# A change to a kernel

A Trainium2 kernel in raw Bass. Each change is traced through the code before it is run; then its result is given, and at the end why.

## The inputs

From the reference program:

~~~python
kernel_name = 'mk_adj_resnorm_d2_adj_r2_ad8b26'
_drawn_inputs = setup_inputs
def setup_inputs(seed: int=0):
    np.random.seed(seed)
    _w = jnp.asarray
    def _rec_inputs():
        import jax
        import jax.numpy as jnp
        _gk = jax.random.key(seed)
        x = -9.806e-05 + 1 * jax.random.normal(jax.random.fold_in(_gk, 1), (4096, 64), jnp.float32)
        _a = jax.random.bernoulli(jax.random.fold_in(_gk, 2), 0.000976562, (4096, 4096))
        _a = jnp.logical_or(_a, jnp.swapaxes(_a, -1, -2))
        _a = jnp.logical_or(_a, jnp.eye(4096, dtype=bool))
        adj = _a.astype(jnp.int32)
        return (x, adj)
    x, adj = _rec_inputs()
    def _L0_gnn_setup():
        import jax, jax.numpy as jnp
        import numpy as np
        ALPHA = 0.2
        NEG_BIG = -9000000000000000.0
        key = jax.random.key(seed)
        k1, k2, k3, k4, k5 = jax.random.split(key, 5)
        N, M, F_in, F_out = (4096, 4096, 64, 64)
        item_embs = jax.random.normal(k1, (N, F_in), dtype=jnp.float32)
        entity_embs = jax.random.normal(k2, (M, F_in), dtype=jnp.float32)
        adj = jax.random.randint(k3, (N, M), 0, 2, dtype=jnp.int32)
        W = jax.random.normal(k4, (F_in, F_out), dtype=jnp.float32)
        a = jax.random.normal(k5, (2 * F_out, 1), dtype=jnp.float32)
        return {'item_embs': item_embs, 'entity_embs': entity_embs, 'adj': adj, 'W': W, 'a': a}
    _L0_gnn_all = _L0_gnn_setup()
    _L0_gnn_in = {k: v for k, v in _L0_gnn_all.items() if k in ('entity_embs', 'W', 'a')}
    del _L0_gnn_all
    def _L1_gnn_setup():
        import jax, jax.numpy as jnp
        import numpy as np
        N = 6144
        IN_C = 64
        OUT_C = 64
        NEG_INF = -1000000000.0
        key = jax.random.key(seed)
        k1, k2, k3, k4 = jax.random.split(key, 4)
        x = jax.random.normal(k1, (N, IN_C), dtype=jnp.float32)
        edge_index = jax.random.randint(k2, (N, N), 0, 2, dtype=jnp.int32)
        weight_w = jax.random.normal(k3, (IN_C, OUT_C), dtype=jnp.float32) * (1.0 / np.sqrt(IN_C))
        weight_a = jax.random.normal(k4, (2 * OUT_C, 1), dtype=jnp.float32) * (1.0 / np.sqrt(OUT_C))
        bias = jnp.zeros((OUT_C,), dtype=jnp.float32)
        return {'x': x, 'edge_index': edge_index, 'weight_w': weight_w, 'weight_a': weight_a, 'bias': bias}
    _L1_gnn_all = _L1_gnn_setup()
    _L1_gnn_in = {k: v for k, v in _L1_gnn_all.items() if k in ('weight_w', 'weight_a', 'bias')}
    del _L1_gnn_all
    return {'x': x, 'adj': adj, 'L0_gnn_entity_embs': _L0_gnn_in['entity_embs'], 'L0_gnn_W': _L0_gnn_in['W'], 'L0_gnn_a': _L0_gnn_in['a'], 'L1_gnn_weight_w': _L1_gnn_in['weight_w'], 'L1_gnn_weight_a': _L1_gnn_in['weight_a'], 'L1_gnn_bias': _L1_gnn_in['bias']}
def setup_inputs(seed=0):
    import zlib
    import numpy as np
    out = dict(_drawn_inputs(seed))
    spreads = {'L1_gnn_bias': (0.0, 0.1)}
    factors = {}
    for name, (base, spread) in spreads.items():
        noise = np.random.default_rng([zlib.crc32(name.encode()), seed]).standard_normal(out[name].shape)
        drawn = base * np.exp(spread * noise) if base else spread * noise
        out[name] = jnp.asarray(drawn.astype(out[name].dtype))
    for name, factor in factors.items():
        out[name] = (out[name] * factor).astype(out[name].dtype)
    return out
~~~

## The kernel

This version passes the check below. Parts that the changes do not touch are left out, as marked.

~~~python
from contextlib import ExitStack
import concourse.bass as bass
from concourse import mybir
F32 = mybir.dt.float32
BF16 = mybir.dt.bfloat16
FP8 = mybir.dt.float8e4
I8 = mybir.dt.int8
I32 = mybir.dt.int32
ALU = mybir.AluOpType
ACT = mybir.ActivationFunctionType
AX = mybir.AxisListType
P = 128
ALPHAS = (0.2, 0.01)
LN_EPS = 1e-5
ONE_AS_INT8, HALF_AS_INT8 = 56.0, 48.0
MASK_MARGIN = 60.0
WIDTHS = ((4, 8, 8, 8, 4), (4, 8, 8, 8, 4))
SEEDS = ((29, 28, 28, 16, 24), (26, 18, 18, 10, 0))
def build(nc, x, adj, E, W0, a0, W1, a1, bias, out):
    N, F = x.shape
    F1 = F + 1
    G = 32
    JT = N // P
    chunks = [(l, sum(w[:c]), w[c]) for l, w in enumerate(WIDTHS) for c in range(len(w))]
    NCH = len(chunks)
    NC = len(WIDTHS[0])
    assert all(sum(w) == JT for w in WIDTHS)
    RT = max(max(w) for w in WIDTHS)
    CW = RT * P
    HALF = N // 2
    Q = 4
    QW = N // 2
    BY_ACT = (slice(0, 4), slice(4, 12, 2), slice(20, 28, 4))
    ACT_TILES = {rt for tiles in BY_ACT for rt in range(JT)[tiles]}
    AHEAD = 2 * (WIDTHS[0][0] + 1)
    SEED_AHEAD, NARROW_SEED_AHEAD = 2, 5
    LAG, NARROW_LAG = 2, 4
    SETUP_AT = 2
    SECOND_S_AT = 16
    SAVE_ACC, PROJECT, SAVE_O, TOTALS_W = 1, 3, 4, 5
    AFTER_WIDE = dict(reciprocal=7, elu=10, sums=13, squares=17, scores=22, rows=25)
    IN_LAST = dict(reciprocal=6, elu=9, sums=13, squares=17, scores=21, rows=23)
    IN_FIRST = dict(reciprocal=6, elu=8, sums=10, squares=13, scores=15, rows=17, maxima=19, second=21)
    IN_LAYER_1 = dict(reciprocal=7, sums=13, squares=18)
    BEHIND_FIRST = 2
    EARLY = (4, 5, 7, 8, 9, 10, 11, 12, 14, 15, 18, 19, 22, 24)
    GT = 4
    PB = 3
    ZB = 3
    AB = 3
    BANK = 512
    FIRSTS = (0, NC)
    LAST = NCH - 1
    KNOWN = JT - WIDTHS[0][-1]
    PART = WIDTHS[1][0]
    assert 2 * PART <= RT and PART // 2 * P <= 512 and max(w[0] for w in WIDTHS[1:]) == PART
    SPREAD = (NC - 2, NC - 1)
    u_scr = nc.dram_tensor("u_row_scratch", [N], BF16, kind="Internal").ap()
    s_scr = nc.dram_tensor("S_rows_scratch", [2, N], F32, kind="Internal").ap()
    with ExitStack() as ctx:
        def sb(name, shape, dt=F32):
            return ctx.enter_context(nc.sbuf_tensor(name, shape, dt))
        def sem(name):
            return ctx.enter_context(nc.semaphore(name))
# ... lines 65 to 69 left out
        PH = CW // 2 + 1
        Pm = sb("Pm", [P, 2 * PB * PH])
        VE = sb("VE", [P, JT, F])
        X = sb("X", [P, JT, F1])
        junk = sb("junk", [P, 2, QW], I8)
        D = sb("D", [P, 2, RT, P], BF16)
        identf = sb("identf", [P, P])
# ... lines 77 to 83 left out
        wbc = sb("wbc", [P, 4, F])
# ... lines 85 to 117 left out
        tanh_bias = sb("tanh_bias", [P, 1])
        acol = sb("acol", [F, 4])
        prod = Pm[:, 0:JT * F].rearrange("p (n f) -> p n f", f=F)
        spare = Pm[:, 2 * PB * PH - HALF:].bitcast(I32)
        landing_in = [H % (AB + 1) if H < 2 * WIDTHS[0][0] else (H - 2 * WIDTHS[0][0]) % AB for H in range(2 * JT)]
        def landing(H):
            return spare if landing_in[H] == AB else adj_in[:, landing_in[H], :]
        def half_before(H):
            return max((h for h in range(H) if landing_in[h] == landing_in[H]), default=-1)
        def landed(H):
            return 16 * sum(landing_in[h] == landing_in[H] for h in range(H + 1))
        columns_of_ones = Pm[:, :].rearrange("p (h c) -> p h c", c=PH)[:, :, PH - 1:PH]
        xprod = S_row[:, :, :].rearrange("p a b -> p (a b)").rearrange("p (n f) -> p n f", f=F)
        arep = tB[0:F, :, :].rearrange("p a b -> p (a b)").rearrange("p (k m) -> p k m", m=P)
        wraw = o[0:F, 0:2, 0:F]
        wT = tA[0:F, 0:2, 0:F]
        wsq = tB[:, 0:2, :]
        SUMS = PART // 2 * P + 1
        assert all(w[0] == PART and 2 * w[0] <= RT for w in WIDTHS)
        totrep = tAB[F:2 * F, RT * (F1 + F) - 2 * P:]
        zps = ctx.enter_context(nc.psum_tensor("zps", [P, ZB, CW], F32))
        acc = ctx.enter_context(nc.psum_tensor("acc", [P, 2, BANK], F32))
        w_loaded, e_loaded, x_loaded = sem("w_loaded"), sem("e_loaded"), sem("x_loaded")
        adj_landed = [sem(f"adj_landed{b}") for b in range(AB + 1)]
        S_landed = [sem("S_landed0"), sem("S_landed1")]
        u_landed = [sem(f"u_landed{c}") for c in range(NC)]
        scr_written, out_written = sem("scr_written"), sem("out_written")
        memsets, ident_done, bias_set = sem("memsets"), sem("ident_done"), sem("bias_set")
        arep_done, wT_turned, wT_saved = sem("arep_done"), sem("wT_turned"), sem("wT_saved")
        wbc_done, wbc_saved, pick_done = sem("wbc_done"), sem("wbc_saved"), sem("pick_done")
        W1p_loaded, W1p_done = sem("W1p_loaded"), sem("W1p_done")
        S_first_written, xprod_done = sem("S_first_written"), sem("xprod_done")
        S_first_landed = [sem("S_first_landed0"), sem("S_first_landed1")]
        udiag_done, uspread_done, u_saved = (
            sem(n) for n in ("udiag_done", "uspread_done", "u_saved"))
        uT_ready, uT_turned, uT_saved = (
            sem(n) for n in ("uT_ready", "uT_turned", "uT_saved"))
        ext_done, ext_turned, ext_diag_done, ext_spread, ebias_done = (
            sem(n) for n in ("ext_done", "ext_turned", "ext_diag_done", "ext_spread", "ebias_done"))
        uS_ready, uS_turned, rows_saved = sem("uS_ready"), sem("uS_turned"), sem("rows_saved")
        ones_set, totrep_saved = sem("ones_set"), sem("totrep_saved")
        totW_done, totW_saved = sem("totW_done"), sem("totW_saved")
        norm2_done, bound_done = sem("norm2_done"), sem("bound_done")
        parts_done, weights_done = sem("parts_done"), sem("weights_done")
        tanh_done, compared, max_done, D_ready = sem("tanh_done"), sem("compared"), sem("max_done"), sem("D_ready")
        turned, z_done, exp_done, pv_done = sem("turned"), sem("z_done"), sem("exp_done"), sem("pv_done")
        seed_done = sem("seed_done")
        acc_saved, proj_done, o_saved = sem("acc_saved"), sem("proj_done"), sem("o_saved")
        flag_added, rden_done, elu_in = sem("flag_added"), sem("rden_done"), sem("elu_in")
        negative_done, elu_done = sem("negative_done"), sem("elu_done")
        y_done, mean_done, sq_done, var_done = sem("y_done"), sem("mean_done"), sem("sq_done"), sem("var_done")
        rstd_done, new_done = sem("rstd_done"), sem("new_done")
        sprod_done, tprod_done = sem("sprod_done"), sem("tprod_done")
        dve_chain, pool_chain = sem("dve_chain"), sem("pool_chain")
        block = ctx.enter_context(nc.Block())
        def layer(C):
            return chunks[C][0]
        def at(what, C):
            table = IN_FIRST if C == NC else IN_LAYER_1 if layer(C) else IN_LAST if C == NC - 1 else AFTER_WIDE
            return table.get(what)
        def R(C):
            return chunks[C][2]
        def xcols(C):
            return slice(chunks[C][1], chunks[C][1] + chunks[C][2])
        def rows(C):
            return slice(chunks[C][1] * P, (chunks[C][1] + chunks[C][2]) * P)
        def written(event):
            return 32 * min(event, SPREAD[0]) + 16 * max(event - SPREAD[0], 0)
        def segments(C):
            if C == NC:
                first_spread = rows(SPREAD[0]).start
                ends = [0, first_spread // 2, first_spread, KNOWN * P, N]
            elif C == NC + 1:
                ends = [0, QW, KNOWN * P, N]
            else:
                ends = [0, QW, N]
            return [slice(a, b) for a, b in zip(ends, ends[1:])]
# ... lines 195 to 205 left out
        def narrow(C):
            return R(C) * P <= BANK
        def one_bank(user):
            return user[0] == "step" and narrow(user[1] // JT)
# ... lines 210 to 220 left out
        def buf(what, number):
            return place[what, number] // 2
        def mask_of(k):
            b = place["step", k]
            return zps[:, b // 2, b % 2 * BANK:b % 2 * BANK + R(k // JT) * P]
        def wait_buf(eng, what, number):
            for before, m in users_before[what, number]:
                eng.wait_ge({"step": exp_done, "sums": o_saved, "rows": rows_saved,
                             "totals W": totW_saved, "u": u_saved}[before],
                            {"rows": m + 2, "u": JT // GT + m - SPREAD[0] + 1}.get(before, m + 1))
# ... lines 231 to 241 left out
        def Pm_of(k, first, cols):
            return Pm[:, Pm_at[k] + first:Pm_at[k] + first + cols]
# ... lines 244 to 250 left out
        def seed_ahead(C):
            return NARROW_SEED_AHEAD if narrow(C) else SEED_AHEAD
        seeds_at, seeds_from = {}, 0
        for k in sorted(seeded_steps):
            C, J = k // JT, k % JT
# ... lines 256 to 258 left out
        def seeded(k):
            return k in seeded_steps
        def seeds(k):
            return sum(seeded(i) for i in range(k))
        def wait_v(eng, H):
            by_act = sum(h // 2 in ACT_TILES for h in range(H + 1))
            if H // 2 in ACT_TILES:
                eng.wait_ge(tanh_done, by_act)
            else:
                eng.wait_ge(compared, H + 1 - by_act)
        def wait_S(eng, C):
            if C < 2:
                eng.wait_ge(S_first_landed[C], 16)
            else:
                eng.wait_ge(S_landed[C % 2], 16 * (C // 2))
        def group_tiles(C):
            return 2 if R(C) > 4 else 1
        def diagonals_of(C):
            return C + 1 + (C > NC)
        def flags_of(C):
            return C + 1 + (C >= NC)
        def u_bank(g):
            return zps[:, g // 2 % ZB, g % 2 * BANK:(g % 2 + 1) * BANK]
        def stored(C):
            return 16 * (C - NC + 1)
        def halves_at(C, J):
            if C + 1 >= NC:
                return []
            first, end = max(AHEAD, 2 * chunks[C + 1][1]), 2 * (chunks[C + 1][1] + R(C + 1))
            return [h for h in range(first, end) if (h - first) * 27 // (end - first) == J]
        def pieces_at(C, J):
# ... lines 290 to 295 left out
            if C == NC:
                n = R(nxt)
                open_ = [(nxt, r, 0) for r in range(len(EARLY) - 2 * R(NC), n)] + [(nxt, r, 1) for r in range(n)]
                return [piece for i, piece in enumerate(open_) if 1 + i * 18 // len(open_) == J] + \
                       [(NC, r, 3) for r in range(R(NC)) if at("maxima", C) + r // 2 == J] + \
                       [(nxt, r, 2) for r in range(n) if at("second", C) + 1 + r * 7 // n == J]
# ... lines 302 to 305 left out
        EXT_T, EXT_S = (0, slice(0, 2)), (1, slice(2, 3))
        def ext_places(event):
            n, cols = event
            w = cols.stop - cols.start
            return w, acc[0:w, 0, 0:P], acc[:, 0, 2 * P + 4 * n:2 * P + 4 * n + w]
        def chain(eng, sem_, count):
            def link(ins):
                count[0] += 1
                ins.then_inc(sem_, 1)
                eng.wait_ge(sem_, count[0])
            return link
        @block.sync
        def _(sp):
            def load_half(H):
                if half_before(H) >= 0:
                    wait_v(sp, half_before(H))
                elif landing_in[H] == AB:
                    sp.wait_ge(ext_done, 1)
                sp.dma_start(landing(H), adj[H // 2 * P:(H // 2 + 1) * P, H % 2 * HALF:(H % 2 + 1) * HALF])\
                    .then_inc(adj_landed[landing_in[H]], 16)
            def load_S(C):
                if C >= 2:
                    sp.wait_ge(z_done, JT * (C - 1) - seeds(JT * (C - 1)))
                    sp.wait_ge(seed_done, seeds(JT * (C - 1)))
                if layer(C):
                    sp.wait_ge(scr_written, written(C - NC + 1))
                sp.dma_start(S_row[:, C % 2, 0:R(C) * P], s_scr[layer(C):layer(C) + 1, rows(C)]
                             .broadcast_to([P, R(C) * P])).then_inc(S_landed[C % 2], 16)
            def store_rows(C):
                sp.wait_ge(rows_saved, C + 2)
                if C not in SPREAD:
                    sp.dma_start(u_scr[rows(C)].rearrange("(n m) -> n m", m=P), rowsU[0:R(C), :])\
                        .then_inc(scr_written, 16)
                sp.dma_start(s_scr[1, rows(C)].rearrange("(n m) -> n m", m=P), rowsS[0:R(C), :])\
                    .then_inc(scr_written, 16)
            def load_u(C):
                sp.dma_start(u_row[:, rows(C)], u_scr[rows(C)].rearrange("(one n) -> one n", one=1)
                             .broadcast_to([P, R(C) * P])).then_inc(u_landed[C], 16)
            def store_out(C):
                sp.wait_ge(new_done, C + 1)
                sp.dma_start(out[rows(C), :].rearrange("(r p) f -> p r f", p=P), tB[:, 0:R(C), :])\
                    .then_inc(out_written, 16)
            sp.dma_start(VE[:, :, :], E.rearrange("(n p) f -> p n f", p=P)).then_inc(e_loaded, 16)
            sp.dma_start(X[:, :, 0:F], x.rearrange("(n p) f -> p n f", p=P)).then_inc(x_loaded, 16)
            for H in range(AHEAD):
                load_half(H)
            for C in range(NCH):
                for J in range(JT):
                    for H in halves_at(C, J):
                        load_half(H)
                    if C == 0 and J == SECOND_S_AT:
                        sp.wait_ge(S_first_written, 16)
                        sp.dma_start(S_row[:, 1, 0:R(1) * P], s_scr[0:1, rows(1)].broadcast_to([P, R(1) * P]))\
                            .then_inc(S_first_landed[1], 16)
                if 1 <= C < NC - 1:
                    store_rows(C - 1)
                    load_S(C + 1)
                elif C == NC - 1:
                    sp.wait_ge(max_done, 2 * JT)
                    sp.wait_ge(scr_written, written(SPREAD[0]))
                    for c in range(SPREAD[0]):
                        load_u(c)
# ... lines 368 to 376 left out
            store_out(LAST)
            sp.wait_ge(out_written, stored(LAST))
        def epilogue(eng, ns, link, C, sums=None, squares=None, inverse=None):
            n = R(C)
# ... lines 381 to 383 left out
            def per_row(t):
                return t.unsqueeze(2).broadcast_to(b3)
            def per_feature(t):
                return t.unsqueeze(1).broadcast_to(b3)
            eng.wait_ge(totW_saved, layer(C) + 1)
            eng.wait_ge(proj_done, C + 1)
            eng.wait_ge(D_ready, flags_of(C))
            link(ns.tensor_tensor(tA[:, 0:n, :], flag[:, C % 2, 0:n].unsqueeze(2).broadcast_to([P, n, F1]),
                                  totW[:, :].unsqueeze(1).broadcast_to([P, n, F1]), ALU.mult))
            eng.wait_ge(o_saved, C + 1)
            if C == NC:
                eng.wait_ge(weights_done, 1)
                link(ns.tensor_tensor(o[:, 0:2 * n, :], o[:, 0:2 * n, :],
                                      part_weight[:, :].unsqueeze(2).broadcast_to([P, 2 * n, F1]), ALU.mult))
                link(ns.tensor_tensor(o[:, 0:n, :], o[:, 0:n, :], o[:, n:2 * n, :], ALU.add))
            ns.tensor_tensor(o[:, 0:n, :], o[:, 0:n, :], tA[:, 0:n, :], ALU.add).then_inc(flag_added, 1)
# ... lines 400 to 403 left out
            if C == 0:
                eng.wait_ge(x_loaded, 16)
            if layer(C) == 0:
                ns.tensor_tensor(tBf, h, xs, ALU.add).then_inc(elu_in, 1)
# ... lines 408 to 422 left out
            if layer(C) == 0 and C not in SPREAD:
                eng.wait_ge(new_done, C + 1)
                ns.tensor_tensor(tAf, xs, per_feature(wbc[:, 2, :]), ALU.mult).then_inc(sprod_done, 1)
                ns.tensor_tensor(tBf, xs, per_feature(wbc[:, 3, :]), ALU.mult).then_inc(tprod_done, 1)
        def reciprocal(C):
            nc.vector.wait_ge(flag_added, C + 1)
            nc.vector.reciprocal(rden[:, 0:R(C)], o[:, 0:R(C), F]).then_inc(rden_done, 1)
        @block.gpsimd
        def _(pool):
            link = chain(pool, pool_chain, [0])
            g = nc.gpsimd
            g.memset(identf[:, :], 0.0).then_inc(ident_done, 1)
            g.memset(W1p[:, :], 0.0).then_inc(memsets, 1)
            g.memset(totW[:, F:F1], float(N)).then_inc(memsets, 1)
            g.memset(ones[:, :], 1.0).then_inc(memsets, 1)
            g.memset(onesb[:, :], 1.0).then_inc(memsets, 1)
            link(g.memset(u_unit[:, :], 1.0 / HALF_AS_INT8))
            link(g.memset(g_unit[:, :], 1.0 / 0.5))
            for tiles in BY_ACT:
                g.memset(u_unit[:, tiles], 1.0 / ONE_AS_INT8).then_inc(memsets, 1)
                g.memset(g_unit[:, tiles], 1.0).then_inc(memsets, 1)
            g.memset(mhalf[:, :], -0.5).then_inc(memsets, 1)
            g.memset(X[:, :, F:F1], 1.0).then_inc(memsets, 1)
            pool.wait_ge(ident_done, 1)
            g.affine_select(out=identf[:, :], in_=identf[:, :], compare_op=ALU.not_equal, fill=1.0,
                            base=0, pattern=[[-1, P]], channel_multiplier=1).then_inc(ident_done, 1)
            def inverse(C):
                pool.wait_ge(var_done, C + 1)
                g.tensor_tensor(rstd[:, 0:R(C)], var[:, 0:R(C)], mhalf[:, 0:R(C)], ALU.pow).then_inc(rstd_done, 1)
            pool.wait_ge(wbc_saved, 1)
            pool.wait_ge(x_loaded, 16)
            g.tensor_tensor(xprod, X[:, :, 0:F], wbc[:, 0, :].unsqueeze(1).broadcast_to([P, JT, F]), ALU.mult)\
                .then_inc(xprod_done, 1)
            pool.wait_ge(rows_saved, 1)
            pool.dma_start(s_scr[0, :].rearrange("(n m) -> n m", m=P), rowsS[:, :]).then_inc(S_first_written, 16)
            pool.wait_ge(S_first_written, 16)
            pool.dma_start(S_row[:, 0, 0:R(0) * P], s_scr[0:1, rows(0)].broadcast_to([P, R(0) * P]))\
                .then_inc(S_first_landed[0], 16)
            pool.wait_ge(memsets, 5)
            pool.wait_ge(W1p_loaded, 80)
            for half in range(2):
                at, cols = slice(half * F, half * F + F - 1), slice(half * F1, half * F1 + F)
                link(g.tensor_tensor(W1p[at, cols], W1p[at, cols], W1_first[at, :], ALU.subtract))
            for half in range(2):
                g.tensor_copy(W1p[:, half * F1 + F:(half + 1) * F1], identf[:, (half + 1) * F - 1:(half + 1) * F])\
                    .then_inc(W1p_done, 1)
            pool.wait_ge(norm2_done, 1)
            link(g.tensor_tensor(norm_inv[:, :], norm2[:, :], mhalf[:, 0:2], ALU.pow))
            g.tensor_tensor(bound[:, :], norm2[:, :], norm_inv[:, :], ALU.mult).then_inc(bound_done, 1)
            for C in range(NCH):
                if C == NC - 2:
                    pool.wait_ge(pv_done, JT * C + JT)
                    g.memset(columns_of_ones, 1.0).then_inc(ones_set, 1)
                if C == LAST:
                    inverse(C)
                else:
                    epilogue(pool, g, link, C, inverse=inverse)
        @block.scalar
        def _(act):
            a = nc.scalar
            for l, (W, weights) in enumerate(((W0, a0), (W1, a1))):
                act.dma_start(wraw[:, l, :], W).then_inc(w_loaded, 16)
                for k in range(2):
                    act.dma_start(acol[:, 2 * l + k:2 * l + k + 1], weights[k * F:(k + 1) * F, :])\
                        .then_inc(w_loaded, 16)
            act.wait_ge(memsets, 1)
            for half in range(2):
                act.dma_start(W1p[half * F:half * F + F - 1, half * F1:half * F1 + F], W1[1:F, :])\
                    .then_inc(W1p_loaded, 16)
                act.dma_start(W1p[half * F + F - 1:half * F + F, half * F1:half * F1 + F],
                              bias.rearrange("(one f) -> one f", one=1)).then_inc(W1p_loaded, 16)
            act.dma_start(W1_first[:, :], W1[0:1, :].broadcast_to([P, F])).then_inc(W1p_loaded, 16)
            def convert(H):
                act.wait_ge(adj_landed[landing_in[H]], landed(H))
                a.activation(v[:, H // 2, H % 2 * HALF:(H % 2 + 1) * HALF], landing(H), ACT.Tanh,
                             bias=tanh_bias[:, :], scale=40.0, saturate=False).then_inc(tanh_done, 1)
            def save_rows(C):
                act.wait_ge(uS_turned, C + 2)
                if C:
                    act.wait_ge(scr_written, written(C))
                else:
                    act.wait_ge(S_first_written, 16)
                if C not in SPREAD:
                    a.activation(rowsU[0:R(C), :], zps[0:R(C), buf("rows", C), 0:P], ACT.Copy)
                a.activation(rowsS[0:R(C), :], zps[0:R(C), buf("rows", C), BANK:BANK + P], ACT.Copy)\
                    .then_inc(rows_saved, 1)
            def save_u(g, sl):
                act.wait_ge(uspread_done, g + 1)
                a.activation(u_row[:, sl], u_bank(g)[:, 0:sl.stop - sl.start], ACT.Copy).then_inc(u_saved, 1)
            def save_spread_u(C):
                act.wait_ge(uspread_done, JT // GT + C - SPREAD[0] + 1)
                act.wait_ge(max_done, 2 * JT)
                a.activation(u_row[:, rows(C)], zps[:, buf("u", C), 0:R(C) * P], ACT.Copy).then_inc(u_saved, 1)
            def weigh_parts():
                act.wait_ge(parts_done, 1)
                a.activation(part_weight[:, :], part_weight[:, :], ACT.Exp).then_inc(weights_done, 1)
            def save_totals(l):
                act.wait_ge(acc_saved, FIRSTS[l] + 1)
                for part in range(1 + l):
                    last = a.activation(totrep[:, part * P:(part + 1) * P],
                                        tAB[F:2 * F, (part + 1) * SUMS - 1:(part + 1) * SUMS].broadcast_to([F, P]),
                                        ACT.Copy)
                last.then_inc(totrep_saved, 1)
            def save_totals_W(l):
                act.wait_ge(totW_done, l + 1)
                if l:
                    act.wait_ge(flag_added, NC)
                a.activation(totW[:, 0:F], zps[:, buf("totals W", l), 0:F], ACT.Copy)\
                    .then_inc(totW_saved, 1)
            def save_acc(C):
# ... lines 533 to 550 left out
            def save_o(C):
# ... lines 552 to 555 left out
                groups = R(C) // n
                z = zps[:, buf("sums", C), :]
                if C == NC:
                    for s in range(2):
# ... lines 560 to 574 left out
                a.activation(o[:, 0:R(C), F].rearrange("p (q r) -> p r q", r=n),
                             z[:, BANK:BANK + 4 * n].rearrange("p (r q) -> p r q", q=4)[:, :, 0:groups],
                             ACT.Copy).then_inc(o_saved, 1)
            def elu_exp(C):
                act.wait_ge(elu_in, C + 1)
                a.activation(tA[:, 0:R(C), 0:F], tB[:, 0:R(C), :], ACT.Relu, scale=-1.0).then_inc(negative_done, 1)
                act.wait_ge(negative_done, C + 1)
                a.activation(o[:, 0:R(C), 0:F], tA[:, 0:R(C), 0:F], ACT.Exp, scale=-1.0).then_inc(elu_done, 1)
            act.wait_ge(bias_set, 1)
            for H in range(SETUP_AT):
                convert(H)
            for g in range(JT // GT):
                save_u(g, slice(g * GT * P, (g + 1) * GT * P))
            for H in range(SETUP_AT, AHEAD):
                convert(H)
            for C in range(NCH):
                act.wait_ge(ebias_done, 3 + 3 * (C >= NC) + 3 * (C > NC))
                wait_S(act, C)
                for J in range(JT):
                    k = JT * C + J
                    if C:
                        if J == SAVE_ACC:
                            save_acc(C - 1)
                        if J == SAVE_O:
                            save_o(C - 1)
                        if J == at("elu", C):
                            elu_exp(C - 1)
                        if layer(C - 1) == 0 and J == at("rows", C) + 1:
                            save_rows(C - 1)
                            if C - 1 in SPREAD:
                                save_spread_u(C - 1)
# ... lines 606 to 621 left out
                        act.wait_ge(turned, k + 1)
                    else:
                        act.wait_ge(z_done, k + 1 - seeds(k))
                    if Pm_step_before[k] >= 0:
                        act.wait_ge(pv_done, Pm_step_before[k] + 1)
                    a.activation(Pm_of(k, 0, R(C) * P), mask_of(k), ACT.Exp,
                                 bias=ebias[:, layer(C), int(seeded(k)), J:J + 1])\
                        .then_inc(exp_done, 1)
            save_acc(LAST)
            save_o(LAST)
        @block.vector
        def _(dve):
            link = chain(dve, dve_chain, [0])
            d = nc.vector
            d.memset(tanh_bias[:, :], -20.0).then_inc(bias_set, 1)
            dve.wait_ge(w_loaded, 96)
            for k in range(4):
                ins = d.tensor_copy(arep[:, k, :], acol[:, k:k + 1].broadcast_to([F, P]))
                ins.then_inc(arep_done, 1)
            dve.wait_ge(ident_done, 2)
            link(d.tensor_copy(identb[:, :], identf[:, :]))
            for q in range(4):
                last = d.tensor_copy(pick[:, q:q + 1], identf[:, q * G:q * G + 1])
            last.then_inc(pick_done, 1)
            dve.wait_ge(wT_turned, 1)
            d.tensor_copy(wT, zps[0:F, 0:2, 0:F]).then_inc(wT_saved, 1)
            dve.wait_ge(wbc_done, 1)
            d.tensor_copy(wbc[:, :, :], zps[:, 1, BANK:BANK + 4 * F].rearrange("p (k f) -> p k f", f=F))\
                .then_inc(wbc_saved, 1)
            dve.wait_ge(wbc_saved, 1)
            dve.wait_ge(e_loaded, 16)
            link(d.tensor_tensor(prod, VE[:, :, :], wbc[:, 1, :].unsqueeze(1).broadcast_to([P, JT, F]), ALU.mult))
            link(d.tensor_reduce(t_col[:, :], prod, AX.X, ALU.add))
            def ext_out(event):
                n, cols = event
                if cols.start == 0:
                    link(d.tensor_reduce(ext[:, 0:1], t_col[:, :], AX.X, ALU.max))
                    link(d.tensor_reduce(ext[:, 1:2], t_col[:, :], AX.X, ALU.min))
                if cols.stop == 3:
                    link(d.tensor_reduce(ext[:, 2:3], s_col[:, :], AX.X, ALU.min))
                negated = slice(max(cols.start, 1), cols.stop)
                d.tensor_scalar(ext[:, negated], ext[:, negated], -1.0, None, ALU.mult).then_inc(ext_done, 1)
            def ext_max(event):
                n, cols = event
                w, turned_ext, spread = ext_places(event)
                dve.wait_ge(ext_turned, n + 1)
                link(d.tensor_reduce(ext_row[0:w, :], turned_ext, AX.X, ALU.max))
                d.tensor_scalar(ext_diag[0:w, 0:w], identf[0:w, 0:w], ext_row[0:w, 0:1], None, ALU.mult)\
                    .then_inc(ext_diag_done, 1)
            def ext_in(event):
                n, cols = event
                w, turned_ext, spread = ext_places(event)
                dve.wait_ge(ext_spread, n + 1)
                link(d.tensor_copy(g3[:, cols], spread))
            def t_scalars(l, g):
                link(d.tensor_scalar(tmin[:, l:l + 1], g[1], -1.0, None, ALU.mult))
                link(d.tensor_tensor(halfR[:, l:l + 1], g[0], g[1], ALU.add))
                link(d.tensor_scalar(halfR[:, l:l + 1], halfR[:, l:l + 1], 0.5, MASK_MARGIN, ALU.mult, ALU.add))
            def s_scalars(l, g):
                al = ALPHAS[l]
                link(d.tensor_scalar(Alo1[:, :], g[2], -(1.0 - al), None, ALU.mult))
                link(d.scalar_tensor_tensor(Alo2[:, :], g[0], -al, Alo1[:, :], ALU.mult, ALU.add))
                link(d.scalar_tensor_tensor(Alo[:, :], g[0], -1.0, Alo2[:, :], ALU.mult, ALU.min))
                link(d.tensor_tensor(K[:, l:l + 1], Alo[:, :], halfR[:, l:l + 1], ALU.subtract))
            def t_columns(l, cols):
                al = ALPHAS[l]
                link(d.tensor_scalar(tau_col[:, l, cols], t_col[:, cols], 1.0 - al, None, ALU.mult))
                d.tensor_scalar(ntau_col[:, l, cols], t_col[:, cols], al - 1.0, None, ALU.mult).then_inc(ebias_done, 1)
            def s_columns(l, cols):
                al = ALPHAS[l]
                link(d.tensor_scalar(S_col[:, l, cols], s_col[:, cols], -(1.0 - al), None, ALU.mult))
                d.tensor_scalar(ebias[:, l, 0, cols], t_col[:, cols], al, K[:, l:l + 1], ALU.mult, ALU.add)\
                    .then_inc(ebias_done, 1)
                d.tensor_scalar(ebias[:, l, 1, cols], t_col[:, cols], K[:, l:l + 1], None, ALU.add)\
                    .then_inc(ebias_done, 1)
            def norms():
                link(d.tensor_tensor(wsq, wbc[:, 2:4, :], wbc[:, 2:4, :], ALU.mult))
                link(d.tensor_reduce(norm2[:, :], wsq, AX.X, ALU.add))
                d.tensor_scalar(norm2[:, :], norm2[:, :], 1.01 * F, 1.0, ALU.mult, ALU.add).then_inc(norm2_done, 1)
            def bounds():
                dve.wait_ge(bound_done, 1)
                g = bound[:, 1:2], bound[:, 1:2], bound[:, 0:1]
                link(d.tensor_scalar(uoff[:, 1:2], bound[:, 1:2], 1.0, None, ALU.add))
                t_scalars(1, g)
                s_scalars(1, g)
            def compare(H):
                dve.wait_ge(adj_landed[landing_in[H]], landed(H))
                d.tensor_scalar(v[:, H // 2, H % 2 * HALF:(H % 2 + 1) * HALF], landing(H), 0.0, 0.5,
                                ALU.is_gt, ALU.subtract, saturate=False).then_inc(compared, 1)
            maxima = [0]
            def row_max(C, r, q):
                at = maxima[0]
                maxima[0] += 1
                rt = chunks[C][1] + r
                cols = segments(C)[q]
                if layer(C) == 0:
                    wait_v(dve, 2 * rt + q)
                if C == 0:
                    dve.wait_ge(u_saved, (q + 1) * QW // (GT * P))
                if C in (NC, NC + 1):
                    for c in range(NC):
                        if cols.start < rows(c).stop and rows(c).start < cols.stop:
                            if c in SPREAD:
                                dve.wait_ge(u_saved, JT // GT + c - SPREAD[0] + 1)
                            else:
                                dve.wait_ge(u_landed[c], 16)
                if at >= 2:
                    dve.wait_ge(max_done, at - 1)
                d.tensor_tensor_reduce(out=junk[:, at % 2, 0:cols.stop - cols.start],
                                       in0=v_bytes[:, rt, cols], in1=u_row[:, cols], scale=1.0, scalar=-3.0e38,
                                       op0=ALU.mult, op1=ALU.max, accum_out=um[:, C % 2, r, q:q + 1])\
                    .then_inc(max_done, 1)
            def row_terms(C, qs):
                l, xc, n = layer(C), xcols(C), R(C)
                al = ALPHAS[l]
                um8_, T_, a_, A_, g_ = (b[:, 0:n] for b in (um8, T8, a8, A8, g8))
                dve.wait_ge(max_done, maxima[0])
                link(d.tensor_reduce(um8_, um[:, C % 2, 0:n, qs], AX.X, ALU.max))
                link(d.tensor_tensor(T_, um8_, u_unit[:, xc], ALU.mult))
                link(d.tensor_scalar(T_, T_, uoff[:, l:l + 1], tmin[:, l:l + 1], ALU.subtract, ALU.max))
                link(d.scalar_tensor_tensor(a_, T_, -al, S_col[:, l, xc], ALU.mult, ALU.subtract))
                link(d.scalar_tensor_tensor(A_, T_, -1.0, a_, ALU.mult, ALU.min))
                link(d.scalar_tensor_tensor(g_, A_, K[:, l:l + 1], g_unit[:, xc], ALU.subtract, ALU.mult))
            def write_diagonals(C, first):
                for r in range(R(C)):
                    last = d.tensor_scalar(D[:, C % 2, first + r, :], identb[:, :], g8[:, r:r + 1], None, ALU.mult)
                last.then_inc(D_ready, 1)
            def write_flags(C, um8_):
                if C >= 2:
                    dve.wait_ge(flag_added, C - 1)
                link(d.tensor_scalar(flag[:, C % 2, 0:R(C)], um8_, 0.0, 1.0, ALU.is_lt, ALU.mult))
            def diagonals(C):
                row_terms(C, slice(0, len(segments(C)) - (C == NC)))
                if C >= 2:
                    dve.wait_ge(turned, JT * (C - 1))
                if C - 2 in SPREAD:
                    dve.wait_ge(uspread_done, JT // GT + C - 2 - SPREAD[0] + 1)
                if C == NC:
                    link(d.tensor_copy(um_known[:, :], um8[:, 0:PART]))
                    d.tensor_copy(g_parts[:, 0, :], g8[:, 0:PART])
                else:
                    write_flags(C, um8[:, 0:R(C)])
                write_diagonals(C, 0)
# ... lines 765 to 775 left out
            def u_diagonals(C):
                n = R(C)
                dve.wait_ge(turned, JT * (C + 1))
                dve.wait_ge(uS_ready, C + 2)
                d.tensor_tensor(D[:, C % 2, 0:n, :], identb[:, :].unsqueeze(1).broadcast_to([P, n, P]),
                                uS[:, 0, 0:n].unsqueeze(2).broadcast_to([P, n, P]), ALU.mult).then_inc(udiag_done, 1)
            def sums(C):
                dve.wait_ge(y_done, C + 1)
                link(d.tensor_reduce(tot1[:, 0:R(C)], tB[:, 0:R(C), :], AX.X, ALU.add))
                d.tensor_scalar(mean[:, 0:R(C)], tot1[:, 0:R(C)], -1.0 / F, None, ALU.mult).then_inc(mean_done, 1)
            def squares(C):
                dve.wait_ge(sq_done, C + 1)
                link(d.tensor_reduce(tot2[:, 0:R(C)], tA[:, 0:R(C), 0:F], AX.X, ALU.add))
                d.tensor_scalar(var[:, 0:R(C)], tot2[:, 0:R(C)], 1.0 / F, LN_EPS, ALU.mult, ALU.add)\
                    .then_inc(var_done, 1)
            def scores(C):
                xc = xcols(C)
                if C in SPREAD:
                    xs = X[:, xc, 0:F]
                    per_feature = [wbc[:, k, :].unsqueeze(1).broadcast_to([P, R(C), F]) for k in (2, 3)]
                    dve.wait_ge(new_done, C + 1)
                    d.tensor_tensor(tA[:, 0:R(C), 0:F], xs, per_feature[0], ALU.mult).then_inc(sprod_done, 1)
# ... lines 798 to 815 left out
            t_columns(0, slice(0, JT))
            dve.wait_ge(xprod_done, 1)
            link(d.tensor_reduce(s_col[:, :], xprod, AX.X, ALU.add))
            d.tensor_scalar(uS[:, 1, :], s_col[:, :], -(1.0 - ALPHAS[0]), None, ALU.mult).then_inc(uS_ready, 1)
            ext_out(EXT_S)
            dve.wait_ge(memsets, 11)
            for n in range(2 * R(0)):
                if n == 1:
                    dve.wait_ge(uS_turned, 1)
                    d.tensor_copy(rowsS[:, :], acc[0:JT, 1, 0:P]).then_inc(rows_saved, 1)
                    ext_max(EXT_S)
                if n == 2:
                    ext_in(EXT_S)
                    s_scalars(0, extremes)
                    s_columns(0, slice(0, JT))
                row_max(0, n // 2, n % 2)
            d.memset(columns_of_ones, 1.0).then_inc(ones_set, 1)
            diagonals(0)
            for C in range(NCH):
                wait_S(dve, C)
                nxt = C + 1
                for J in range(JT):
                    k = JT * C + J
                    if C:
                        if J == at("reciprocal", C) + BEHIND_FIRST * (C - 1 in FIRSTS):
                            reciprocal(C - 1)
                        if J == at("sums", C):
                            sums(C - 1)
                        if J == at("squares", C):
                            squares(C - 1)
                        if J == at("scores", C):
# ... lines 847 to 859 left out
                        d.scalar_tensor_tensor(z, S_row[:, C % 2, 0:R(C) * P], tau_col[:, layer(C), J:J + 1], z,
                                               ALU.max, ALU.add).then_inc(z_done, 1)
                    for H in halves_at(C, J):
                        if H // 2 not in ACT_TILES:
                            compare(H)
                    if C == NC and J == at("second", C):
                        second_diagonals()
                    for piece in pieces_at(C, J):
                        row_max(*piece)
                    if J == JT - 2 and nxt < NCH:
                        diagonals(nxt)
            epilogue(dve, d, link, LAST, sums, squares)
        @block.tensor
        def _(pe):
            t = nc.tensor
            pe.wait_ge(w_loaded, 96)
            pe.wait_ge(ident_done, 2)
            for l in range(2):
                last = t.transpose(zps[0:F, l, 0:F], wraw[:, l, :], identf[0:F, 0:F])
            last.then_inc(wT_turned, 1)
            pe.wait_ge(arep_done, 4)
            pe.wait_ge(wT_saved, 1)
            for k in range(4):
                last = t.matmul(zps[:, 1, BANK + k * F:BANK + (k + 1) * F], arep[:, k, :], wT[:, k // 2, :],
                                start=True, stop=True)
            last.then_inc(wbc_done, 1)
            def turn_rows(C):
                pe.wait_ge(uS_ready, C + 2)
                wait_buf(pe, "rows", C)
                z, n = buf("rows", C), R(C)
                if C not in SPREAD:
                    t.transpose(zps[0:n, z, 0:P], uS[:, 0, 0:n], identf[:, :])
                t.transpose(zps[0:n, z, BANK:BANK + P], uS[:, 1, 0:n], identf[:, :]).then_inc(uS_turned, 1)
            def spread_u_rows(g):
                if g >= 2 * ZB:
                    pe.wait_ge(u_saved, g - 2 * ZB + 1)
                for i in range(GT):
                    n = g * GT + i
                    last = t.matmul(u_bank(g)[:, i * P:(i + 1) * P], identb[0:JT, n:n + 1].broadcast_to([JT, P]),
                                    rowsU[:, :], start=i == 0, stop=True, skip_group_check=True)
                last.then_inc(uspread_done, 1)
            def spread_u(C):
                pe.wait_ge(udiag_done, C - SPREAD[0] + 1)
                wait_buf(pe, "u", C)
                for r in range(0, R(C), GT):
                    last = t.matmul(zps[:, buf("u", C), r * P:(r + GT) * P], onesb[:, :],
                                    D[:, C % 2, r:r + GT, :].rearrange("p n m -> p (n m)"), start=True, stop=True)
                last.then_inc(uspread_done, 1)
            def turn_ext(event):
                n, cols = event
                w, turned_ext, spread = ext_places(event)
                pe.wait_ge(ext_done, n + 1)
                t.transpose(turned_ext, ext[:, cols], identf[:, :]).then_inc(ext_turned, 1)
            def spread_ext(event):
                n, cols = event
                w, turned_ext, spread = ext_places(event)
                pe.wait_ge(ext_diag_done, n + 1)
                t.matmul(spread, ones[0:w, 0:1].broadcast_to([w, P]), ext_diag[0:w, 0:w], start=True, stop=True)\
                    .then_inc(ext_spread, 1)
            def totals_W(l):
                pe.wait_ge(totrep_saved, l + 1)
                wait_buf(pe, "totals W", l)
                if l:
                    pe.wait_ge(W1p_done, 2)
                for part in range(1 + l):
                    last = t.matmul(zps[:, buf("totals W", l), 0:F], totrep[:, part * P:(part + 1) * P],
                                    (identf[F:2 * F, F:2 * F], W1p[F:2 * F, F1:F1 + F])[l],
                                    start=part == 0, stop=part == l)
                last.then_inc(totW_done, 1)
            def project(C):
# ... lines 930 to 944 left out
                for r in range(n):
                    last = t.matmul(zps[:, z, BANK + r * 4:BANK + r * 4 + groups],
                                    acc_dens[0:groups * G, r * P:(r + 1) * P], pick[0:groups * G, 0:groups],
                                    start=True, stop=True)
                last.then_inc(proj_done, 1)
            def product(k):
                C, J = k // JT, k % JT
# ... lines 952 to 975 left out
            def last_product(C, J, of):
                if narrow(C) and of == C:
                    return JT * C + J - (NARROW_LAG if J % 2 else JT)
                return JT * C + J - LAG
            pe.wait_ge(memsets, 12)
            turn_ext(EXT_T)
            spread_ext(EXT_T)
            pe.wait_ge(uT_ready, 1)
            t.transpose(acc[0:JT, 1, 3 * P:4 * P], uS[:, 0, 0:JT], identf[:, :]).then_inc(uT_turned, 1)
            pe.wait_ge(uT_saved, 1)
            pe.wait_ge(wbc_saved, 1)
            for g in range(JT // GT):
                spread_u_rows(g)
            pe.wait_ge(uS_ready, 1)
            t.transpose(acc[0:JT, 1, 0:P], uS[:, 1, 0:JT], identf[:, :]).then_inc(uS_turned, 1)
            turn_ext(EXT_S)
            spread_ext(EXT_S)
            pe.wait_ge(pick_done, 1)
            pe.wait_ge(u_saved, JT // GT)
            next_product = 0
            for C in range(NCH):
                pe.wait_ge(D_ready, diagonals_of(C))
                for J in range(JT):
                    k = JT * C + J
                    if C - 1 in FIRSTS and J == TOTALS_W:
                        totals_W(layer(C))
                    if C:
                        if J == PROJECT:
                            project(C - 1)
                        if J == at("rows", C):
                            turn_rows(C - 1)
                            if C - 1 in SPREAD:
                                spread_u(C - 1)
                    second = C == NC and J >= KNOWN
                    if second and J == KNOWN:
# ... lines 1011 to 1016 left out
                    for r in range(R(C)):
                        last = t.matmul(mask[:, r * P:(r + 1) * P],
                                        v[:, chunks[C][1] + r, J * P:(J + 1) * P], D[:, C % 2, PART * second + r, :],
                                        start=(r * P % BANK == 0 and not seeded(k)), stop=True,
                                        skip_group_check=True)
                    last.then_inc(turned, 1)
                    while next_product <= last_product(C, J, next_product // JT):
# ... lines 1024 to 1028 left out
_INS = ["x", "adj", "L0_gnn_entity_embs", "L0_gnn_W", "L0_gnn_a", "L1_gnn_weight_w", "L1_gnn_weight_a", "L1_gnn_bias"]
def kernel(**inputs):
# ... lines 1031 to 1035 left out
    for name in _INS:
        a = _np.ascontiguousarray(inputs[name])
        arrays[f"in_{name}"] = a
        args.append(nc.dram_tensor(f"in_{name}", a.shape, mybir.dt.from_np(a.dtype), kind="ExternalInput").ap())
    out = nc.dram_tensor("out", inputs["x"].shape, F32, kind="ExternalOutput").ap()
# ... lines 1041 to 1044 left out
~~~

## The check

Each version is built for the chip and then run in the instruction-level simulator with its race detector on. The run must end, and the outputs must be finite and agree with the reference within bounds. A version can fail by a data race, a semaphore race, a deadlock, NaN or inf, wrong values, a read of memory that it has not written, or a refusal by the build. The simulator fills memory that was never written with NaN and refuses most reads of bytes that still belong to an earlier tile.

## Change 1, to the kernel above

~~~diff
--- before.py
+++ after.py
@@ -137,7 +137,8 @@
         totrep = tAB[F:2 * F, RT * (F1 + F) - 2 * P:]
         zps = ctx.enter_context(nc.psum_tensor("zps", [P, ZB, CW], F32))
         acc = ctx.enter_context(nc.psum_tensor("acc", [P, 2, BANK], F32))
-        w_loaded, e_loaded, x_loaded = sem("w_loaded"), sem("e_loaded"), sem("x_loaded")
+        w_loaded = [sem("w_loaded0"), sem("w_loaded1")]
+        e_loaded, x_loaded = sem("e_loaded"), sem("x_loaded")
         adj_landed = [sem(f"adj_landed{b}") for b in range(AB + 1)]
         S_landed = [sem("S_landed0"), sem("S_landed1")]
         u_landed = [sem(f"u_landed{c}") for c in range(NC)]
@@ -345,6 +346,7 @@
                 sp.wait_ge(new_done, C + 1)
                 sp.dma_start(out[rows(C), :].rearrange("(r p) f -> p r f", p=P), tB[:, 0:R(C), :])\
                     .then_inc(out_written, 16)
+            sp.dma_start(wraw[:, 0, :], W0).then_inc(w_loaded[0], 16)
             sp.dma_start(VE[:, :, :], E.rearrange("(n p) f -> p n f", p=P)).then_inc(e_loaded, 16)
             sp.dma_start(X[:, :, 0:F], x.rearrange("(n p) f -> p n f", p=P)).then_inc(x_loaded, 16)
             for H in range(AHEAD):
@@ -480,11 +482,11 @@
         @block.scalar
         def _(act):
             a = nc.scalar
-            for l, (W, weights) in enumerate(((W0, a0), (W1, a1))):
-                act.dma_start(wraw[:, l, :], W).then_inc(w_loaded, 16)
-                for k in range(2):
-                    act.dma_start(acol[:, 2 * l + k:2 * l + k + 1], weights[k * F:(k + 1) * F, :])\
-                        .then_inc(w_loaded, 16)
+            for k in range(2):
+                act.dma_start(acol[:, k:k + 1], a0[k * F:(k + 1) * F, :]).then_inc(w_loaded[0], 16)
+            act.dma_start(wraw[:, 1, :], W1).then_inc(w_loaded[1], 16)
+            for k in range(2):
+                act.dma_start(acol[:, 2 + k:3 + k], a1[k * F:(k + 1) * F, :]).then_inc(w_loaded[1], 16)
             act.wait_ge(memsets, 1)
             for half in range(2):
                 act.dma_start(W1p[half * F:half * F + F - 1, half * F1:half * F1 + F], W1[1:F, :])\
@@ -587,6 +589,7 @@
                 save_u(g, slice(g * GT * P, (g + 1) * GT * P))
             for H in range(SETUP_AT, AHEAD):
                 convert(H)
+            act.wait_ge(wbc_saved, 2)
             for C in range(NCH):
                 act.wait_ge(ebias_done, 3 + 3 * (C >= NC) + 3 * (C > NC))
                 wait_S(act, C)
@@ -634,20 +637,25 @@
             link = chain(dve, dve_chain, [0])
             d = nc.vector
             d.memset(tanh_bias[:, :], -20.0).then_inc(bias_set, 1)
-            dve.wait_ge(w_loaded, 96)
-            for k in range(4):
-                ins = d.tensor_copy(arep[:, k, :], acol[:, k:k + 1].broadcast_to([F, P]))
-                ins.then_inc(arep_done, 1)
+            def repeat_weights(l):
+                dve.wait_ge(w_loaded[l], 48)
+                for k in range(2 * l, 2 * l + 2):
+                    d.tensor_copy(arep[:, k, :], acol[:, k:k + 1].broadcast_to([F, P])).then_inc(arep_done, 1)
+            def save_turned_W(l):
+                dve.wait_ge(wT_turned, l + 1)
+                d.tensor_copy(wT[:, l, :], zps[0:F, l, 0:F]).then_inc(wT_saved, 1)
+            def save_weights(l):
+                dve.wait_ge(wbc_done, l + 1)
+                d.tensor_copy(wbc[:, 2 * l:2 * l + 2, :], zps[:, 1, BANK + 2 * l * F:BANK + (2 * l + 2) * F]
+                              .rearrange("p (k f) -> p k f", f=F)).then_inc(wbc_saved, 1)
+            repeat_weights(0)
             dve.wait_ge(ident_done, 2)
             link(d.tensor_copy(identb[:, :], identf[:, :]))
             for q in range(4):
                 last = d.tensor_copy(pick[:, q:q + 1], identf[:, q * G:q * G + 1])
             last.then_inc(pick_done, 1)
-            dve.wait_ge(wT_turned, 1)
-            d.tensor_copy(wT, zps[0:F, 0:2, 0:F]).then_inc(wT_saved, 1)
-            dve.wait_ge(wbc_done, 1)
-            d.tensor_copy(wbc[:, :, :], zps[:, 1, BANK:BANK + 4 * F].rearrange("p (k f) -> p k f", f=F))\
-                .then_inc(wbc_saved, 1)
+            save_turned_W(0)
+            save_weights(0)
             dve.wait_ge(wbc_saved, 1)
             dve.wait_ge(e_loaded, 16)
             link(d.tensor_tensor(prod, VE[:, :, :], wbc[:, 1, :].unsqueeze(1).broadcast_to([P, JT, F]), ALU.mult))
@@ -695,6 +703,7 @@
                 d.tensor_scalar(ebias[:, l, 1, cols], t_col[:, cols], K[:, l:l + 1], None, ALU.add)\
                     .then_inc(ebias_done, 1)
             def norms():
+                dve.wait_ge(wbc_saved, 2)
                 link(d.tensor_tensor(wsq, wbc[:, 2:4, :], wbc[:, 2:4, :], ALU.mult))
                 link(d.tensor_reduce(norm2[:, :], wsq, AX.X, ALU.add))
                 d.tensor_scalar(norm2[:, :], norm2[:, :], 1.01 * F, 1.0, ALU.mult, ALU.add).then_inc(norm2_done, 1)
@@ -828,6 +837,12 @@
                     ext_in(EXT_S)
                     s_scalars(0, extremes)
                     s_columns(0, slice(0, JT))
+                if n == 3:
+                    repeat_weights(1)
+                if n == 4:
+                    save_turned_W(1)
+                if n == 5:
+                    save_weights(1)
                 row_max(0, n // 2, n % 2)
             d.memset(columns_of_ones, 1.0).then_inc(ones_set, 1)
             diagonals(0)
@@ -872,17 +887,17 @@
         @block.tensor
         def _(pe):
             t = nc.tensor
-            pe.wait_ge(w_loaded, 96)
+            def spread_weights(l):
+                pe.wait_ge(w_loaded[l], 48)
+                t.transpose(zps[0:F, l, 0:F], wraw[:, l, :], identf[0:F, 0:F]).then_inc(wT_turned, 1)
+                pe.wait_ge(arep_done, 2 * l + 2)
+                pe.wait_ge(wT_saved, l + 1)
+                for k in range(2 * l, 2 * l + 2):
+                    last = t.matmul(zps[:, 1, BANK + k * F:BANK + (k + 1) * F], arep[:, k, :], wT[:, l, :],
+                                    start=True, stop=True)
+                last.then_inc(wbc_done, 1)
             pe.wait_ge(ident_done, 2)
-            for l in range(2):
-                last = t.transpose(zps[0:F, l, 0:F], wraw[:, l, :], identf[0:F, 0:F])
-            last.then_inc(wT_turned, 1)
-            pe.wait_ge(arep_done, 4)
-            pe.wait_ge(wT_saved, 1)
-            for k in range(4):
-                last = t.matmul(zps[:, 1, BANK + k * F:BANK + (k + 1) * F], arep[:, k, :], wT[:, k // 2, :],
-                                start=True, stop=True)
-            last.then_inc(wbc_done, 1)
+            spread_weights(0)
             def turn_rows(C):
                 pe.wait_ge(uS_ready, C + 2)
                 wait_buf(pe, "rows", C)
@@ -992,6 +1007,8 @@
             spread_ext(EXT_S)
             pe.wait_ge(pick_done, 1)
             pe.wait_ge(u_saved, JT // GT)
+            spread_weights(1)
+            pe.wait_ge(wbc_saved, 2)
             next_product = 0
             for C in range(NCH):
                 pe.wait_ge(D_ready, diagonals_of(C))
~~~

### Trace

1. The diff, in order.
   - `w_loaded` becomes two semaphores.
   - SP issues the `wraw[:, 0, :]` load (in `o`) first, onto `w_loaded[0]`.
   - ACT issues two `a0` columns onto `w_loaded[0]`, then `W1` and two `a1` columns onto `w_loaded[1]`.
   - ACT waits `wbc_saved` 2 before the chunk loop.
   - DVE gets `repeat_weights`, `save_turned_W` and `save_weights` per layer. Layer 0 stays at the head.
   - `norms` waits `wbc_saved` 2.
   - DVE runs layer 1's three pieces at n = 3, 4, 5 of the first maxima loop.
   - PE gets `spread_weights(l)`, with l = 0 at the head and l = 1 after `pe.wait_ge(u_saved, JT // GT)`, followed by a wait for `wbc_saved` 2. Layer 1 touches zps banks 2 and 3.

2. Load counts. `w_loaded[0]` gets 16 from SP and 2 × 16 from ACT, 48 in all. `w_loaded[1]` gets 3 × 16 = 48 from ACT. Each wait asks for 48, the full total, so no subset of the DMAs can meet it. The Trainium skill states that the full increment means the data has landed, and this is what is waited for.

3. Could the counted semaphores be met early? `arep_done` goes 2 then 4, and `wT_turned`, `wT_saved`, `wbc_done` and `wbc_saved` go 1 then 2. DVE reaches n = 3 only after `row_max(0, 1, 0)` and earlier trips. The trip n = 1 waits `u_saved` for (1+1)·2048/512 = 8, which needs all eight `spread_u_rows`, and PE issues these after `wbc_saved` 1. So layer 1's increments follow every layer 0 wait. Closed.

4. Is there a cycle? PE reaches `spread_weights(1)` after `ext_diag_done` for `EXT_S` (DVE n = 1), `pick_done` and `u_saved` 8 (ACT, before its later converts). DVE at n = 3 raises `arep_done` to 4; at n = 4 it needs `wT_turned` 2, which PE gives after `w_loaded[1]` alone; it then raises `wT_saved` to 2; PE multiplies; at n = 5 DVE saves. The maxima of trips 3 and 4 need row tiles 1 and 2, which ACT converts within `range(SETUP_AT, AHEAD)` (halves 2 to 9), ahead of its new wait. R(0) = 4 gives 8 trips, so n = 5 exists. No cycle appears there.

5. `norms` now waits for a value raised at n = 5 on its own queue. Its call is in left-out lines. If it stood in the setup, DVE would stop for ever; if it stands in the chunk loop, it closes. Its result is first needed by Pool before `epilogue` of chunk 0, so a loop placement is consistent. The printed lines do not decide it, and no fault is claimed.

6. Aliased SBUF: `wraw` lies in `o`, `wT` in `tA`, and `arep` in `tB`. Layer 1's copies live longer now. ACT's next writes there are `save_acc(0)` and `save_o(0)` at C = 1, after its own `wbc_saved` 2. Pool's writes follow `norm2_done`, which follows `norms` and its wait. `wsq` covers `arep[:, 0]`, whose last reader PE is behind `wbc_saved`. The reads of `wbc[:, 2:4]` on Pool are ordered through `norm2_done`. Setup reads only `wbc` 0 and 1 in the printed lines, both saved with layer 0.

7. PSUM access order. zps has 3 × 1024 fp32, so 6 banks. `zps[0:F, 1, 0:F]` is bank 2, and `zps[:, 1, BANK + k*F ...]` for k = 2, 3 is bank 3, columns 128 to 255. `u_bank(g)` for g = 0..7 uses banks 0, 1, 2, 3, 4, 5, 0, 1, all saved at `u_saved` 8. Mask steps begin after PE's `wbc_saved` 2, and ACT's wait keeps anything it writes into zps in its chunk loop behind the same value. No bank collision is found.

8. Are the written bits of banks 2 and 3 still what the mask steps need? The mask matmul has `start=(r * P % BANK == 0 and not seeded(k))`. In a seeded step every matmul therefore has `start=False`, and ACT goes straight from `turned` to `Exp` with `ebias[:, l, 1, J]`, skipping the DVE `max`/`add`. That second bias is `t_col + K`, against `al * t_col + K`. It supplies t, so the bank must already hold relu(S − tau) when the mask is added: max(S, tau) + al·t = relu(S − tau) + t. `ntau_col` is the matching bias. The seed instruction itself is left out, but it reads S_row, since `load_S` waits `seed_done`, and the mask matmuls must add to it.

9. By the Trainium skill, ScalarE and VectorE writes neither set nor clear the bits; a matmul without `first_mm` adds where the bit is set and overwrites where it is clear; a `first_mm` matmul clears the whole 2 KiB bank over the quadrants that it writes. So a seed survives only if an earlier matmul left the bits set over the bank.

10. Before the change, the weight matmuls came first, then `spread_u_rows`. For each g, i = 0 starts and i = 1..3 do not, so all 4 × 128 = 512 columns on 128 partitions were left set. All six banks were fully set when chunk 0 began.

11. After the change, in bank 3, k = 2 with `start=True` clears 512 columns and sets 128 to 191. Then k = 3 with `start=True` clears them again and sets 192 to 255. Bits are left on 64 of 512 columns, on all partitions. Bank 2 has the transpose of 64 × 64, a single-shot write: where it clears, partitions 0 to 63 keep bits on only 64 columns. Nothing printed after this sets the other bits before the chunk loop; `wbc_saved` 2 only orders.

12. Chunk 0 has R = 4, 512 columns, one bank per step. `SEEDS[0][0]` is 29, which reads as 29 of 32 seeded steps, so only three can start afresh. The choice and the placement are partly left out. For the fault to vanish, the first steps in banks 2 and 3 would both have to be among those three. With the first three steps unseeded and banks taken in turn, step 3 in bank 3 is still seeded; with the three spread evenly, both are seeded.

13. In such a step the four matmuls overwrite the seed on 448 of 512 columns of bank 3. The exponent loses relu(S − tau). With `W` and `a` of unit spread and F = 64, scores have a spread of tens, so dominant neighbours in that column tile lose their weight for rows of chunk 0. Afterwards the bits are set, so later steps are right. The result stays finite where other weights remain; an empty denominator is possible but less likely.

14. Weighing: semaphores, SBUF aliases and bank order hold on the printed lines. The call site of `norms` is the remaining risk for a hang. The moved `start=True` matmuls clear bits that seeded steps depend on, on every schedule and without a build error. The forecast is wrong values.

Verdict before the run: it gives wrong values (chance of passing: 10 in 100).

### Result

The version passed the check.

## Why change 1 passed

A near version failed with a data race:

~~~text
PsumBankConflict: PSUM bank conflict (core 0): Activation WRITE(zps) and the earlier PE WRITE(zps) both use PSUM bank 2, partitions 0-31, and nothing orders them: the earlier instruction is PE instruction #42 and engine Activation is only synchronized with PE instructions through #41.
Prior Instruction I-3467 :  PE Matmult wait:S[w_loaded1]>=48 out=[dt.float32@zps_set+1024:[[3072, 64], [1, 64]]] in=[dt.float32@identf_set:[[128, 64], [1, 64]], dt.float32@o_set+65:[[520, 64], [1, 64]]] start_tensor_calc=True stop_tensor_calc=True is_transpose=True tile_size=(64, 64) tile_position=(0, 0)  update:S[wT_turned]++1
[cut]
~~~

From that version to this one:

~~~diff
--- before.py
+++ after.py
@@ -590,4 +590,5 @@
             for H in range(SETUP_AT, AHEAD):
                 convert(H)
+            act.wait_ge(wbc_saved, 2)
             for C in range(NCH):
                 act.wait_ge(ebias_done, 3 + 3 * (C >= NC) + 3 * (C > NC))
~~~

The most exposed place is zps bank 2. Layer 1's transpose now writes `zps[0:F, l, 0:F]` with l = 1 after the maxima have begun, while ACT is about to enter its chunk loop.

The near version's message names this pair: an Activation write of zps and PE instruction #42, the transpose waiting on `w_loaded1`. Counting PE from the printed code gives 3 for layer 0, 2 for `EXT_T`, 1 for `uS`, 32 for `spread_u_rows`, 1 for the second `uS` and 2 for `EXT_S`. That is 41, so #42 is the moved transpose. ACT's `ebias_done` wait of 3 covers only through #41, because `s_columns` follows `ext_in` and its `ext_spread` wait. The ACT write is likely a seed; that line is left out.

The added `act.wait_ge(wbc_saved, 2)` closes it. `save_weights(1)` waits `wbc_done` 2, raised by the last layer 1 matmul, behind the transpose in PE's queue. PE's own `wbc_saved` wait keeps mask matmuls behind DVE's read of bank 3.

The deciding rule, from the message and the Trainium skill, is that two engines on one bank and quadrant need an order. The skill reports a hardware error for such overlaps. The near version was not run on a chip.

The trace in hindsight. Steps 13 and 14 went wrong as a forecast: "The exponent loses relu(S − tau)" was taken to exceed the check's bounds without sizing it. Adjacency has a density of about 0.00195, so 128 × 448 positions in bank 3 hold about 112 off-diagonal neighbour pairs, and 64 × 448 in bank 2 about 56, for one step each. A step with J below 4 adds up to 128 and 64 self pairs. Only pairs with S above tau would change.

Step 12 guessed at which steps are seeded. For bank 2 the message bears it out: it suggests that ACT is the first user there in the chunk loop, so in that bank the bit concern does not vanish that way. For bank 3 no printed line decides.

By the Trainium skill, a `start=True` write clears the whole bank's bits over the quadrants written, so seeds could be overwritten there. The pass shows either a simulator that clears less, an error inside the bounds, or unseen lines that restore the bits. No run printed separates these, and the chip is not settled. Step 7 did name the line that closes the race.

To carry over. When late PE work is moved into PSUM banks that another engine is about to write, check that this engine waits for a semaphore raised after the last moved instruction. Before forecasting wrong values from cleared written-bits, count how many entries that matter they reach.
